# A change to a kernel

A Trainium2 kernel in raw Bass. Each change is traced through the code before it is run; then its result is given, and at the end why.

## The inputs

From the reference program:

~~~python
kernel_name = 'mk_macaron_d4_jaxref_r8_e379b7'
~~~

The reference program's inputs, by name, type and shape:

~~~text
L0_attn_x: float32 [16, 256, 128]
L0_attn_w_qkv: float32 [384, 128]
L0_attn_w_out: float32 [128, 128]
L0_ffn_Wg: float32 [128, 8]
L0_ffn_bg: float32 [8]
L0_ffn_We: float32 [8, 128, 128]
L0_ffn_be: float32 [8, 128]
L1_attn_wq: float32 [128, 128]
L1_attn_bq: float32 [128]
L1_attn_wk: float32 [128, 128]
L1_attn_bk: float32 [128]
L1_attn_wv: float32 [128, 128]
L1_attn_bv: float32 [128]
L1_attn_wo: float32 [128, 128]
L1_attn_bo: float32 [128]
L1_ffn_router_w: float32 [128, 16]
L1_ffn_router_b: float32 [16]
L1_ffn_w_gate: float32 [16, 128, 176]
L1_ffn_w_up: float32 [16, 128, 176]
L1_ffn_w_down: float32 [16, 176, 128]
L1_ffn_sw_gate: float32 [128, 176]
L1_ffn_sw_up: float32 [128, 176]
L1_ffn_sw_down: float32 [176, 128]
L2_attn_Wq: float32 [8, 128, 128]
L2_attn_bq: float32 [8, 128]
L2_attn_Wk: float32 [8, 128, 128]
L2_attn_bk: float32 [8, 128]
L2_attn_Wv: float32 [8, 128, 128]
L2_attn_bv: float32 [8, 128]
L2_attn_Wo: float32 [8, 128, 128]
L2_attn_bo: float32 [8, 128]
L2_attn_g1: float32 [8, 128]
L2_attn_be1: float32 [8, 128]
L2_attn_g2: float32 [8, 128]
L2_attn_be2: float32 [8, 128]
L2_attn_W1: float32 [8, 128, 512]
L2_attn_c1: float32 [8, 512]
L2_attn_W2: float32 [8, 512, 128]
L2_attn_c2: float32 [8, 128]
L2_attn_gf: float32 [128]
L2_attn_bef: float32 [128]
L2_ffn_gate_w: float32 [8, 128]
L2_ffn_gate_b: float32 [8]
L2_ffn_w1: float32 [8, 128, 176]
L2_ffn_b1: float32 [8, 176]
L2_ffn_w3: float32 [8, 128, 176]
L2_ffn_b3: float32 [8, 176]
L2_ffn_w2: float32 [8, 176, 128]
L2_ffn_b2: float32 [8, 128]
L2_ffn_sw1: float32 [128, 176]
L2_ffn_sb1: float32 [176]
L2_ffn_sw3: float32 [128, 176]
L2_ffn_sb3: float32 [176]
L2_ffn_sw2: float32 [176, 128]
L2_ffn_sb2: float32 [128]
L3_attn_Wqkv: float32 [384, 128]
L3_attn_Wout: float32 [128, 128]
L3_ffn_weight: float32 [128, 128]
L3_ffn_bias: float32 [128]
~~~

## The kernel

This version passes the check below. Parts that the changes do not touch are left out, as marked.

~~~python
import concourse.bass as bass
from concourse import mybir
from concourse.alu_op_type import AluOpType as ALU
import numpy as np
F32 = mybir.dt.float32
BF16 = mybir.dt.bfloat16
U32 = mybir.dt.uint32
ACT = mybir.ActivationFunctionType
AX = mybir.AxisListType
P = 128
B, S, D = 16, 256, 128
N = B * S
TPC = 4
CH = TPC * P
NCHUNK = N // CH
G = 2
H, HD = 16, 8
LN_EPS = 1e-5
class Mark:
    def __init__(self, lane, n, before=False):
        self.lane, self.n, self.before = lane, n, before
class Lane:
    def __init__(self, prog, name, eng, unit=1, primed=True):
        self.prog, self.name, self.eng, self.unit, self.primed = prog, name, eng, unit, primed
        self.sem = prog.nc.alloc_semaphore(f"{name}_steps")
        self.n = 0
        self.base = 0
        self.waited = {}
    def done(self, ins):
        ins.then_inc(self.sem, self.unit)
        self.n += 1
        return Mark(self, self.n)
    def need(self, *marks, apart=False):
        for m in marks:
            if m is None:
                continue
            seen = self.waited.get(m.lane.name)
            key = (0 if m.before else 1, m.n)
            if seen is not None and seen >= key:
                continue
            self.waited[m.lane.name] = key
            self.eng.wait_ge(m.lane.sem, m.lane.value(m))
            if apart:
                self.eng.sem_inc(self.prog.apart, 1)
    def value(self, m):
        if self.prog.index is None:
            return self.base + self.unit * m.n
        per = self.prog.steps[self.prog.loop_name].get(self.name, 0)
        assert self.primed or not m.before
        return self.base + self.unit * (self.prog.index * per + (m.n if m.before or not self.primed else per + m.n))
class Program:
    def __init__(self, nc, known):
        self.nc = nc
        self.first_build = known is None
        self.steps, self.tags = ({}, {}) if known is None else known
        self.T = Lane(self, "tensor", nc.tensor)
        self.V = Lane(self, "vector", nc.vector)
        self.A = Lane(self, "scalar", nc.scalar)
        self.G = Lane(self, "gpsimd", nc.gpsimd)
        self.S = Lane(self, "sync", nc.sync)
        self.lanes = [self.T, self.V, self.A, self.G]
        self.apart = nc.alloc_semaphore("waits_apart")
        self.index = None
        self.loop_name = None
    def dma_lane(self, name, eng):
        lane = Lane(self, name, eng, 16, primed=eng is not self.nc.gpsimd)
        self.lanes.append(lane)
        return lane
    def start_section(self):
        self.nc.all_engine_barrier()
        for lane in self.lanes:
            if lane.primed:
                lane.eng.sem_clear(lane.sem)
            lane.n = 0
            lane.waited = {}
        self.S.waited = {}
        self.nc.all_engine_barrier()
    def loop(self, name, count, body):
# ... lines 79 to 82 left out
        if count == 1:
            body(0)
        else:
# ... lines 86 to 89 left out
            with self.nc.Fori(0, count) as i:
# ... lines 91 to 93 left out
        for lane in self.lanes:
            if self.first_build:
                self.steps[name][lane.name] = lane.n
            assert self.steps[name][lane.name] == lane.n
            if lane.unit > 1 and lane.n:
                total = lane.unit * lane.n * (count if count == 1 or not lane.primed else count + 1)
                lane.eng.wait_ge(lane.sem, lane.base + total)
                if not lane.primed:
                    lane.base += total
    def tag(self, name, mark):
        self.tags[(self.loop_name, name)] = (mark.lane.name, mark.n)
        return mark
    def before(self, name):
        lane, n = self.tags.get((self.loop_name, name), ("vector", 0))
# ... lines 108 to 119 stand in the diff
        turn += 1
        if next(program, live) is live:
            live.remove(entry)
        else:
            entry[:3] = clock + pace[min(phase, len(pace) - 1)], turn, phase + 1
class Chip:
    def __init__(self, nc, prog, x_dram, out_dram):
        self.nc, self.prog = nc, prog
        self.T, self.V, self.A, self.G, self.S = prog.T, prog.V, prog.A, prog.G, prog.S
        self.buffers = {}
        self.x = self.sb("x", [P, N // P * D])
        self.bank = [[nc.alloc_psum_tensor(f"bank{g}{k}", [P, CH], F32) for k in range(4)] for g in range(G)]
        self.s_load = nc.alloc_semaphore("loads")
        self.s_store = nc.alloc_semaphore("stores")
        self.loads = 0
        self.last = {}
    def sb(self, name, shape, dtype=F32):
        if name not in self.buffers:
            self.buffers[name] = (self.nc.alloc_sbuf_tensor(name, shape, dtype), list(shape), dtype)
        t, s, d = self.buffers[name]
        assert s == list(shape) and d == dtype, name
        return t
    def quarter(self, g, j):
        return self.sb(f"heads{g}", [P, 4 * CH])[:, j * CH:(j + 1) * CH]
    def load(self, name, dram, dtype=F32):
        t = self.sb(name, list(dram.shape), dtype)
        self.nc.sync.dma_start(t[:, :], dram).then_inc(self.s_load, 16)
        self.loads += 1
        return t
    def latest(self, name):
        return self.last.get(name) or self.prog.before(name)
    def keep(self, name, mark):
        self.last[name] = self.prog.tag(name, mark)
        return mark
    def chunk(self, n):
        return self.x[:, bass.ts(n, TPC * D)]
    def free(self, g):
# ... lines 157 to 166 stand in the diff
def tiles(ap, inner=P):
    return ap.rearrange("p (t d) -> p t d", d=inner)
def load_chunk(c, ci, g, last):
    xc = c.sb(f"xc{g}", [P, CH])
# ... lines 171 to 197 stand in the diff
    return xn, m
def transpose_chunk(c, g, src, ready, bank, name="xnT", scale=None, bias=None):
    T, A, nc = c.T, c.A, c.nc
    dst = c.sb(f"{name}{g}", [P, CH])
    T.need(ready)
    for t in range(TPC):
        m = T.done(nc.tensor.transpose(bank[:, tile(t)], src[:, tile(t)], c.ident[:, :]))
    A.need(m)
    m = A.done(nc.scalar.activation(dst[:, :], bank[:, :], ACT.Identity,
                                    scale=1.0 if scale is None else scale, bias=0.0 if bias is None else bias))
    return dst, m
def router(c, g, xnT, xnT_ready, bank, n_experts, w_router, logit_bias=None, choice_bias=None):
    T, V, A, nc, E = c.T, c.V, c.A, c.nc, n_experts
# ... lines 211 to 213 left out
    wide = lambda ap: ap[:, :].unsqueeze(2).broadcast_to([P, TPC, E])
# ... lines 215 to 219 left out
    for t in range(TPC):
        m = T.done(nc.tensor.matmul(bank[:, t * E:t * E + E], xnT[:, tile(t)], w_router, start=True, stop=True))
    yield
    V.need(m)
    if logit_bias is not None:
        m = V.done(nc.vector.tensor_tensor(by_tile(logits[:, :]), by_tile(bank[:, 0:W]),
                                           logit_bias.unsqueeze(1).broadcast_to([P, TPC, E]), ALU.add))
# ... lines 227 to 234 left out
    m = A.done(nc.scalar.activation(probs[:, :], logits[:, :], ACT.Exp))
    yield
    V.need(m)
    m = V.done(nc.vector.tensor_reduce(row_sum[:, :], by_tile(probs[:, :]), AX.X, ALU.add))
    V.need(m)
    m = V.done(nc.vector.reciprocal(row_sum[:, :], row_sum[:, :]))
    V.need(m)
    m = V.done(nc.vector.tensor_tensor(by_tile(probs[:, :]), by_tile(probs[:, :]), wide(row_sum), ALU.mult))
    ranked = probs
    if choice_bias is not None:
        V.need(m)
        ranked = choice
        m = V.done(nc.vector.tensor_tensor(by_tile(choice[:, :]), by_tile(probs[:, :]),
                                           choice_bias.unsqueeze(1).broadcast_to([P, TPC, E]), ALU.add))
    V.need(m, apart=True)
    for t in range(TPC):
        m = V.done(nc.vector.max(top[:, t * 8:t * 8 + 8], ranked[:, t * E:t * E + E]))
    V.need(m, apart=True)
# ... lines 253 to 258 left out
    for k, hot in enumerate((hot0, hot1)):
        nth = indexf[:, :].rearrange("p (t k) -> p t k", k=8)[:, :, k:k + 1].broadcast_to([P, TPC, E])
        m = V.done(nc.vector.tensor_tensor(by_tile(hot[:, :]), c.expert_ids[:, 0:E].unsqueeze(1).broadcast_to([P, TPC, E]),
                                           nth, ALU.is_equal))
    V.need(m)
    m = V.done(nc.vector.tensor_tensor(hot0[:, :], hot0[:, :], hot1[:, :], ALU.add))
    yield
    return probs, hot0, m
def normalised_weights(c, g, E, probs, chosen, m, eps):
    V, nc = c.V, c.nc
# ... lines 269 to 271 left out
    m = V.done(nc.vector.tensor_tensor(probs[:, :], probs[:, :], chosen[:, :], ALU.mult))
    V.need(m)
    m = V.done(nc.vector.tensor_reduce(row_sum[:, :], by_tile(probs[:, :]), AX.X, ALU.add))
    V.need(m)
    if eps:
        m = V.done(nc.vector.tensor_scalar(row_sum[:, :], row_sum[:, :], eps, None, ALU.add))
        V.need(m)
    m = V.done(nc.vector.reciprocal(row_sum[:, :], row_sum[:, :]))
    V.need(m)
    m = V.done(nc.vector.tensor_tensor(by_tile(probs[:, :]), by_tile(probs[:, :]),
                                       row_sum[:, :].unsqueeze(2).broadcast_to([P, TPC, E]), ALU.mult))
    return m
E0 = 8
def linear_experts(c, ci, g):
    T, V, A, nc = c.T, c.V, c.A, c.nc
    bank = c.bank[g]
    xc, m = load_chunk(c, ci, g, [c.free(g)])
    yield
    xn, m = yield from layer_norm(c, g, xc, m)
    xnT, xnT_ready = transpose_chunk(c, g, xn, m, bank[0])
    yield
    probs, chosen, m = yield from router(c, g, xnT, xnT_ready, bank[1], E0, c.w["L0_Wg"][:, :],
# ... lines 294 to 298 left out
    for t in range(TPC):
        m = T.done(nc.tensor.transpose(bank[1][0:E0, tile(t)], probs[:, t * E0:t * E0 + E0], c.ident[:, :]))
# ... lines 301 to 312 left out
    free = [None] * 4
    turn = {}
    for pair in range(TPC // 2):
        for half in range(2):
            made = {}
            for t in (2 * pair, 2 * pair + 1):
                k = (2 * half + t) % 4
                T.need(free[k])
                made[t] = T.done(nc.tensor.matmul(bank[k][:, :], xnT[:, tile(t)],
                                                  c.w["L0_WeT"][:, half * 512:half * 512 + 512],
                                                  start=True, stop=True))
            yield
            for e in range(4):
                for t in (2 * pair, 2 * pair + 1):
                    k = (2 * half + t) % 4
                    V.need(made[t], turn.get(t))
                    col = t * E0 + half * 4 + e
# ... lines 330 to 339 left out
SCALE = HD ** -0.5
BPC = CH // S
QT = S // P
KV = 2 * P + 1
def project_heads(c, g, xnT, ready, w, name, free=None):
    T, V, nc, bank = c.T, c.V, c.nc, c.bank[g]
    out = c.sb(f"{name}{g}", [P, CH])
    swapped = c.sb(f"swapped{g}", [P, CH])
# ... lines 348 to 355 left out
    free = V.done(nc.vector.tensor_tensor(by_batch(swapped[:, :]), by_batch(bank[1][:, :]), table(1), ALU.mult))
# ... lines 357 to 359 left out
def split_rows(c, g, src, ready):
    Gp, nc = c.G, c.nc
    out = c.sb(f"kv{g}", [P, TPC * KV])
    def split(t, free):
        part = out[:, t % 2 * CH:(t % 2 + 1) * CH]
# ... lines 365 to 369 left out
def softmax_attention(c, ci, g, weights, mask, whole_batch):
    T, V, A, nc = c.T, c.V, c.A, c.nc
    bank = c.bank[g]
    w_q, w_k, w_v, w_o = weights
    xc, m = load_chunk(c, ci, g, [c.free(g)])
    yield
    xn, m = yield from layer_norm(c, g, xc, m)
    xnT, xnT_ready = transpose_chunk(c, g, xn, m, bank[0])
    yield
    q, q_ready, free = yield from project_heads(c, g, xnT, [xnT_ready], w_q, "q")
    k, k_ready, free = yield from project_heads(c, g, xnT, [free], w_k, "k", q_ready)
    k_heads = c.sb(f"heads{g}", [P, 4 * CH])
    A.need(k_ready)
    for j in range(4):
        k_ready = A.done(nc.scalar.activation(k_heads[:, j * CH:(j + 1) * CH], k[:, :], ACT.Copy,
                                              scale=c.w["every_fourth"][:, j:j + 1]))
# ... lines 386 to 394 left out
    exps, expsT = c.sb(f"exps{g}", [P, 4 * S]), c.sb(f"expsT{g}", [P, 4 * S])
# ... lines 396 to 405 left out
    def score(u):
# ... lines 407 to 424 left out
        for a in range(n):
            cols = slice(a * nk * P, (a + 1) * nk * P)
            expd[u] = A.done(nc.scalar.activation(
                exps[:, s * CH + cols.start:s * CH + cols.stop], bank[s][:, cols], ACT.Exp,
                bias=row_max[:, 4 * s + a:4 * s + a + 1], scale=SCALE, accum_out=row_sum[:, 4 * s + a:4 * s + a + 1]))
# ... lines 430 to 440 left out
    def turn(u):
# ... lines 442 to 446 left out
        eng, copy = (A, nc.scalar.copy) if nk > 1 else (V, nc.vector.tensor_copy)
# ... lines 448 to 480 left out
def add_projection(c, ci, g, xc, attT, ready, w_o, bias=None):
    T, V, nc, bank = c.T, c.V, c.nc, c.bank[g]
# ... lines 483 to 501 left out
VW = HD + 1
def feature_map(c, g, bank, ready, bias, neg_bias, bias1, out, tmp):
    A, V, nc = c.A, c.V, c.nc
# ... lines 505 to 509 left out
    return V.done(nc.vector.scalar_tensor_tensor(out=out[:, :], in0=bank[:, :], scalar=bias1, in1=tmp[:, :],
                                                 op0=ALU.add, op1=ALU.max))
def linear_attention(c, ci, g):
    T, V, A, nc = c.T, c.V, c.A, c.nc
    bank = c.bank[g]
    w, cols = c.w["L1_wqkvo"], c.w["L1_cols"]
    xc, m = load_chunk(c, ci, g, [c.free(g)])
    yield
    xn, m = yield from layer_norm(c, g, xc, m)
    xnT, m = transpose_chunk(c, g, xn, m, bank[0])
    yield
    T.need(m)
    q, k, tmp, tmp2 = (c.sb(f"{n}{g}", [P, CH]) for n in ("q", "k", "swapped", "att"))
    v = c.sb(f"values{g}", [P, TPC * H * VW])
    mq = T.done(nc.tensor.matmul(bank[1][:, :], w[:, 0:P], xnT[:, :], start=True, stop=True))
    mk = T.done(nc.tensor.matmul(bank[2][:, :], w[:, P:2 * P], xnT[:, :], start=True, stop=True))
# ... lines 526 to 528 left out
    q_ready = feature_map(c, g, bank[1], mq, cols[:, 0:1], cols[:, 1:2], cols[:, 2:3], q, tmp)
    k_ready = feature_map(c, g, bank[2], mk, cols[:, 3:4], cols[:, 4:5], cols[:, 5:6], k, tmp2)
# ... lines 531 to 539 left out
    for j in range(4):
        qz_ready = A.done(nc.scalar.activation(q_heads[:, j * CH:(j + 1) * CH], q[:, :], ACT.Copy,
                                               scale=c.w["every_fourth"][:, j:j + 1]))
    q_heads = q_heads[:, :].rearrange("p (j n) -> p j n", j=4)
    k_tok, state = c.sb(f"k_tok{g}", [P, BPC * P]), c.sb(f"state{g}", [P, BPC * H * VW])
# ... lines 545 to 558 left out
    att = c.sb(f"att{g}", [P, CH])
    expsT = c.sb(f"expsT{g}", [P, 4 * S])
    den = c.sb(f"inverse{g}", [P, H])
# ... lines 562 to 580 left out
    def weigh_values(u):
# ... lines 582 to 594 left out
        if r == 3:
            sums = bank[2][:, 0:H * VW].rearrange("p (h e) -> p h e", e=VW)
# ... lines 597 to 615 left out
    V, nc, cols = c.V, c.nc, c.w["L1_cols"]
# ... lines 617 to 620 left out
def more_layouts(f, rows):
    half = HD // 2
# ... lines 623 to 638 left out
    col = lambda v: v.reshape(-1, 1)
# ... lines 640 to 653 left out
F = 176
E1, CAPACITY = 16, 640
E2 = 8
def spread_weights(c, g, E, weights, m, bank):
    T, V, A, nc = c.T, c.V, c.A, c.nc
    K = 3 * (E + 1)
# ... lines 660 to 667 left out
    src = weights
    for k in range(3):
        m = V.done(nc.vector.tensor_copy(p4[:, :, k, 0:E], by_tile(src[:, :])))
        V.need(m)
        if k < 2:
            m = V.done(nc.vector.tensor_tensor(by_tile(rest[:, :]), by_tile(src[:, :]), p4[:, :, k, 0:E], ALU.subtract))
            V.need(m)
            src = rest
    yield
    T.need(m, apart=True)
# ... lines 678 to 681 left out
    ready = A.done(nc.scalar.copy(partsT[:, :], bank_bf[0:K, 0:CH]))
    full = c.sb(f"parts_f32_{g}", [K, CH])
    return partsT, full, A.done(nc.scalar.copy(full[:, :], bank_bf[0:K, 0:CH]))
def experts(c, g, E, xnT, partsT, ready, full, hidden, bias):
    T, V, A, nc, bank = c.T, c.V, c.A, c.nc, c.bank[g]
    w = c.w[f"ffn{E}"]
    rows = -(-(E + 1) * F // P)
# ... lines 689 to 696 left out
    read = None
    used = [None, None]
    pending = None
    def down_project(r, m):
        T.need(m)
        for t in range(TPC):
            used[r % 2] = T.done(nc.tensor.matmul(bank[3][:, tile(t)], hids[r % 2][:, tile(t)], down[:, tile(r)],
                                                  start=(r == 0 and t == 0 and not bias), stop=(r == rows - 1),
                                                  skip_group_check=True))
    for r in range(rows):
# ... lines 707 to 716 left out
        read = V.done(nc.vector.tensor_tensor(hid[:, :], act[:, :], bank[2][:, :], ALU.mult))
# ... lines 718 to 722 left out
    A, V, nc = c.A, c.V, c.nc
# ... lines 724 to 732 left out
def product_experts(c, ci, g):
    V, nc = c.V, c.nc
    xc, m = load_chunk(c, ci, g, [c.free(g)])
    yield
    xn, m = yield from layer_norm(c, g, xc, m)
    xnT, ready = transpose_chunk(c, g, xn, m, c.bank[g][0])
# ... lines 739 to 752 left out
HALF = CAPACITY // 2
# ... lines 754 to 756 left out
EXPERTS_WIDTH = max(4 * GATED_WIDTH + G * 4 * CAPACITY, N + 2 * 2100)
def prepare_routing(c):
    nc, V, prog = c.nc, c.V, c.prog
    c.bins = nc.dram_tensor("bins", (SPARE + G * 2 * TPC * P, D), F32, kind="Internal").ap()
# ... lines 761 to 765 left out
    nc.sync.dma_start(c.bins[0:SPARE, :].rearrange("(t p) d -> p t d", p=P),
                      zero[:, :].unsqueeze(1).broadcast_to([P, SPARE // P, D])).then_inc(zeroed, 16)
# ... lines 768 to 773 left out
def count_earlier(c, g, chosen, m, counts, bank):
    T, V, nc, W = c.T, c.V, c.nc, TPC * E1
# ... lines 776 to 781 left out
    T.done(nc.tensor.matmul(bank[:, 0:W], c.w["earlier"][:, :], chosen_bf[:, :], start=True, stop=False,
                            skip_group_check=True))
# ... lines 784 to 795 left out
def choose_rows(c, g, probs, chosen, counts, m):
    V, nc, K = c.V, c.nc, 2 * TPC
# ... lines 798 to 816 left out
    V.done(nc.vector.scalar_tensor_tensor(out=weight, in0=weight, scalar=0.5, in1=within[:, :],
                                          op0=ALU.mult, op1=ALU.mult))
    expert = c.sb(f"indexf{g}", [P, TPC * 8])[:, :].rearrange("p (t k) -> p k t", k=8)[:, 0:2, :]
    for rows in (result_row, place[:, :]):
        rows = rows.rearrange("p (k t) -> p k t", k=2)
# ... lines 822 to 834 left out
    T, V, A, nc, bank = c.T, c.V, c.A, c.nc, c.bank[g]
    T.need(*ready)
    for part, (at, rows) in enumerate(((0, P), (P, F - P))):
# ... lines 838 to 846 left out
def down(c, w, hidden, out, t, first=True):
    T, nc = c.T, c.nc
    T.done(nc.tensor.matmul(out, hidden[0][:, tile(t)], w[:, 2 * F:2 * F + P], start=True, stop=False,
                            skip_group_check=True))
    return T.done(nc.tensor.matmul(out, hidden[1][0:F - P, tile(t)], w[0:F - P, 2 * F + P:2 * F + 2 * P],
                                   start=False, stop=True, skip_group_check=True))
def route_tokens(c, ci, g):
    T, V, Gp, nc, bank = c.T, c.V, c.G, c.nc, c.bank[g]
    xc, m = load_chunk(c, ci, g, [c.free(g)])
    yield
    xn, m = yield from layer_norm(c, g, xc, m)
    xnT, ready = transpose_chunk(c, g, xn, m, bank[0])
# ... lines 859 to 862 left out
    m2 = yield from count_earlier(c, g, chosen, m, counts, bank[2])
# ... lines 864 to 867 left out
    V.need(m, apart=True)
    V.done(nc.vector.tensor_copy(c.routes[:, bass.ts(ci, 4 * TPC)], route[:, :]))
    Gp.need(m, apart=True)
# ... lines 871 to 876 left out
    hidden = [c.quarter(g, k) for k in range(2)]
# ... lines 878 to 890 left out
def expert_buffers(c):
    place, at = c.sb("experts", [P, EXPERTS_WIDTH]), [0]
# ... lines 893 to 898 left out
def fetch_weights(c, n, expert):
    w = expert_buffers(c)[0][n]
    src = c.d["dram_experts"][bass.ds(expert, 1), :, :].rearrange("a p n -> (a p) n")
    return c.keep(f"weights{n}", c.weights_in[n].done(c.nc.sync.dma_start(w, src)))
def fetch_bin(c, g, expert):
    src = c.bins[bass.ds(expert * CAPACITY, CAPACITY), :].rearrange("(t p) d -> p t d", p=P)
    return c.keep(f"bin{g}", c.bin_in[g].done(c.nc.sync.dma_start(tiles(expert_buffers(c)[1][g]), src)))
def run_expert(c, expert, g, n):
    T, V, A, S, nc, bank = c.T, c.V, c.A, c.S, c.nc, c.bank[g]
    weights, bins, binsT, hidden = expert_buffers(c)
    w, rows, rowsT, hidden = weights[n], bins[g], binsT[g], hidden[g]
    T.need(c.latest(f"bin{g}"), c.latest(f"read2_{g}"), c.latest(f"read3_{g}"))
    for t in range(BT):
        to = bank[3][:, tile(t)] if t < 4 else bank[2][:, 0:P]
        m = T.done(nc.tensor.transpose(to, rows[:, tile(t)], c.ident[:, :]))
    S.need(m, apart=True)
# ... lines 915 to 919 left out
    ready = [m, c.latest(f"weights{n}")]
    for h in range(2):
        part = slice(h * HALF, (h + 1) * HALF)
        m = yield from gate_and_up(c, g, w, rowsT[:, part], HALF, [x[:, part] for x in hidden], ready, None)
        ready = [m]
# ... lines 925 to 929 left out
    S.need(m, apart=True)
# ... lines 931 to 934 left out
    m2 = A.done(nc.scalar.copy(rowsT[:, 0:CH], bank[3][:, :]))
    c.keep(f"read2_{g}", m1)
    c.keep(f"read3_{g}", m2)
    S.need(m1, m2, apart=True)
# ... lines 939 to 941 left out
def gather_results(c, ci, g):
    V, Gp, nc = c.V, c.G, c.nc
    K = 2 * TPC
    route, rows = c.sb(f"route{g}", [P, 2 * K]), c.sb(f"bin_row{g}", [P, K], U32)
    V.need(c.free(g), apart=True)
# ... lines 947 to 949 left out
    xc, _ = load_chunk(c, ci, g, [])
    result = [c.sb(f"{name}{g}", [P, CH]) for name in ("q", "k")]
    Gp.need(m, apart=True)
# ... lines 953 to 963 left out
    for t in range(TPC):
        m = V.done(nc.vector.scalar_tensor_tensor(out=result[0][:, tile(t)], in0=result[1][:, tile(t)],
                                                  scalar=route[:, TPC + t:TPC + t + 1],
                                                  in1=result[0][:, tile(t)], op0=ALU.mult, op1=ALU.add))
    V.need(m)
    m = V.done(nc.vector.tensor_tensor(c.chunk(ci), result[0][:, :], xc[:, :], ALU.add))
    c.finish(g, m)
    yield
def routed_experts_stage(c, name):
    prog = c.prog
    c.routes = c.sb("routes", [P, NCHUNK * 4 * TPC])
    prog.start_section()
    c.V.done(c.nc.vector.memset(c.sb("expert_counts", [P, E1])[:, :], 0.0))
    run_chunks(c, name, route_tokens, SCHEDULE["route"])
    def first_loads(_):
        for n in range(2 * G):
            fetch_weights(c, n, n)
        for g in range(G):
            fetch_bin(c, g, g)
    prog.loop(name + "_first_loads", 1, first_loads)
    def four_experts(i):
        c.last = {}
        side_by_side([run_expert(c, i * (2 * G) + n, n % G, n) for n in range(2 * G)], *SCHEDULE["expert"])
    prog.loop(name + "_experts", E1 // (2 * G), four_experts)
    run_chunks(c, name + "_gather", gather_results, SCHEDULE["gather"])
BLOCK = 32
FP6_MAX = 7.5
def quantise(c, name, src, m, n, free):
    V, nc = c.V, c.nc
    W, nb = n * P, n * P // BLOCK
    dst, magic = c.sb(f"{name}", [P, W]), c.sb(f"{name}_magic" if n == 1 else name.replace("att", "q"), [P, W])
    scale = c.sb(f"{name}_scale", [P, nb])
    blocks = lambda ap: ap.rearrange("p (b k) -> p b k", k=BLOCK)
    spread = scale[:, :].unsqueeze(2).broadcast_to([P, nb, BLOCK])
    V.need(m, free)
    m = V.done(nc.vector.tensor_reduce(scale[:, :], blocks(src[:, :]), AX.X, ALU.max, apply_absolute_value=True))
    V.need(m)
    m = V.done(nc.vector.tensor_scalar(scale[:, :], scale[:, :], 1.0 / FP6_MAX, 1e-30, ALU.mult, ALU.max))
    inverse = c.sb(f"{name}_inverse", [P, nb])
    V.need(m)
    m = V.done(nc.vector.reciprocal(inverse[:, :], scale[:, :]))
    V.need(m)
    m = V.done(nc.vector.tensor_tensor(blocks(dst[:, :]), blocks(src[:, :]),
                                       inverse[:, :].unsqueeze(2).broadcast_to([P, nb, BLOCK]), ALU.mult))
# ... lines 1008 to 1012 left out
    m = V.done(nc.vector.tensor_scalar(magic[:, :], magic[:, :], 1.0, 1.5 * 2.0 ** 20, ALU.max, ALU.mult))
    V.need(m)
    m = V.done(nc.vector.tensor_tensor(dst[:, :], dst[:, :], magic[:, :], ALU.add))
# ... lines 1016 to 1019 left out
    m = V.done(nc.vector.tensor_tensor(blocks(dst[:, :]), blocks(dst[:, :]), spread, ALU.mult))
    return dst, m
def setup_quantised_linear(c):
    T, A, nc = c.T, c.A, c.nc
    steps = quantise(c, "weight_q", c.w["L3_weight"], None, 1, None)
    while True:
# ... lines 1026 to 1032 left out
    m = T.done(nc.tensor.transpose(c.bank[0][0][:, 0:P], dst[:, :], c.ident[:, :]))
    A.need(m)
    A.done(nc.scalar.copy(c.weight_qT[:, :], c.bank[0][0][:, 0:P]))
def quantised_linear(c, ci, g):
    T, V, nc, bank = c.T, c.V, c.nc, c.bank[g]
    xc, m = load_chunk(c, ci, g, [c.free(g)])
    yield
    xn, m = yield from layer_norm(c, g, xc, m)
    xq, m = yield from quantise(c, f"att{g}", xn, m, TPC, None)
# ... lines 1042 to 1048 left out
    m = V.done(nc.vector.tensor_tensor(tiles(xn[:, :]), tiles(bank[1][:, :]),
                                       c.w["L3_bias"][:, :].unsqueeze(1).broadcast_to([P, TPC, D]), ALU.add))
    V.need(m)
    m = V.done(nc.vector.scalar_tensor_tensor(out=c.chunk(ci), in0=xn[:, :], scalar=0.5, in1=xc[:, :],
                                              op0=ALU.mult, op1=ALU.add))
    c.finish(g, m)
    yield
SETUPS.update(ffn3a=setup_quantised_linear, ffn3b=setup_quantised_linear)
def expert_layouts(f, rows):
    def chunks(gate, up, down, E):
        n = -(-(E + 1) * F // P)
        pad = n * P - (E + 1) * F
        g, u = (np.pad(np.concatenate(list(a), 1), ((0, 0), (0, pad))).reshape(D, n, P) for a in (gate, up))
        dn = np.pad(np.concatenate(list(down), 0), ((0, pad), (0, 0))).reshape(n, P, D).transpose(1, 0, 2)
        return np.concatenate([np.stack([g, u], 2).reshape(D, -1), dn.reshape(P, -1)], 1)
    def gated(gate, up, down):
        rest = np.pad(down[P:], ((0, 2 * P - F), (0, 0)))
        return np.concatenate([gate, up, down[:P], rest], 1)
# ... lines 1067 to 1070 left out
    def biases(a, shared):
        n = -(-(E2 + 1) * F // P)
        v = np.concatenate([a.reshape(-1), shared])
        return np.pad(v, (0, n * P - v.size)).reshape(n, P).T
    cat = lambda experts, shared: list(experts) + [shared]
    b2 = np.concatenate([f["L2_ffn_b2"], f["L2_ffn_sb2"][None]], 0)
    out = {
        "L1_router": f["L1_ffn_router_w"], "L1_router_b": rows(f["L1_ffn_router_b"]),
        "shared16": gated(f["L1_ffn_sw_gate"], f["L1_ffn_sw_up"], f["L1_ffn_sw_down"]),
        "dram_experts": np.concatenate([np.stack([gated(*(f["L1_ffn_w_" + n][e] for n in ("gate", "up", "down")))
                                                  for e in range(E1)]), np.zeros((4, P, GATED_WIDTH), np.float32)]),
        "spare_rows": (np.arange(2 * TPC)[None, :] * P + np.arange(P)[:, None]),
        "L2_gateT": f["L2_ffn_gate_w"].T, "L2_gate_b": rows(f["L2_ffn_gate_b"]),
        "ffn8": chunks(cat(f["L2_ffn_w1"], f["L2_ffn_sw1"]), cat(f["L2_ffn_w3"], f["L2_ffn_sw3"]),
                       cat(f["L2_ffn_w2"], f["L2_ffn_sw2"]), E2),
        "L2_b13": np.stack([biases(f["L2_ffn_b1"], f["L2_ffn_sb1"]), biases(f["L2_ffn_b3"], f["L2_ffn_sb3"])],
                           2).reshape(P, -1),
        "L2_b2": np.concatenate([b2, b2, b2], 0),
        "selectors8": selectors(E2),
        "earlier": np.arange(P)[:, None] < np.arange(P)[None, :],
        "L3_weight": f["L3_ffn_weight"], "L3_bias": rows(f["L3_ffn_bias"]),
    }
    return {k: np.ascontiguousarray(v, dtype=np.float32) for k, v in out.items()}
# ... lines 1094 to 1230 stand in the diff
    xn, m = yield from layer_norm(c, g, xc, m)
    c.T.need(m)
    for t in range(TPC):
        m = c.T.done(c.nc.tensor.transpose(c.bank[g][0][:, tile(t)], xn[:, tile(t)], c.ident[:, :]))
    c.A.need(m)
    m = c.A.done(c.nc.scalar.copy(c.hT[:, bass.ts(ci, CH)], c.bank[g][0][:, :]))
    c.finish(g, m)
    yield
def leave_encoder(c, ci, g):
    T, V, nc, bank = c.T, c.V, c.nc, c.bank[g]
    h = c.sb(f"xnT{g}", [P, CH])
    V.need(c.free(g))
    m = V.done(nc.vector.tensor_copy(h[:, :], c.hT[:, bass.ts(ci, CH)]))
    xc, mx = load_chunk(c, ci, g, [])
    yield
    T.need(m)
    for t in range(TPC):
        m = T.done(nc.tensor.transpose(bank[0][:, tile(t)], h[:, tile(t)], c.ident[:, :]))
    yield
    xn, m = yield from layer_norm(c, g, bank[0], m)
    gf, bef = (c.w["L2_final"][:, k * D:(k + 1) * D].unsqueeze(1).broadcast_to([P, TPC, D]) for k in range(2))
    V.need(m)
    m = V.done(nc.vector.tensor_tensor(tiles(xn[:, :]), tiles(xn[:, :]), gf, ALU.mult))
    V.need(m)
    m = V.done(nc.vector.tensor_tensor(tiles(xn[:, :]), tiles(xn[:, :]), bef, ALU.add))
    V.need(m, mx)
    m = V.done(nc.vector.tensor_tensor(c.chunk(ci), xn[:, :], xc[:, :], ALU.add))
    c.finish(g, m)
    yield
def encoder_stage(c, name):
    nc = c.nc
    place = c.sb("experts", [P, EXPERTS_WIDTH])
    c.hT = place[:, 0:N]
    wt = [place[:, N + k * LAYER_WIDTH:N + (k + 1) * LAYER_WIDTH] for k in range(2)]
    arrived = [nc.alloc_semaphore(f"layer_weights{k}_arrived") for k in range(2)]
    def fetch(k, layer):
        nc.sync.dma_start(wt[k][:, :], c.d["dram_layers"][bass.ds(layer, 1), :, :].rearrange("a p n -> (a p) n"))\
            .then_inc(arrived[k], 16)
    fetch(0, 0)
    run_chunks(c, "enter", enter_encoder, SCHEDULE["enter"])
    with nc.Fori(0, L2 // 2) as pair:
        for k in range(2):
            nc.sync.wait_ge(arrived[k], 16)
# ... lines 1274 to 1280 stand in the diff
def encoder_layouts(f, rows):
    layers = []
    for n in range(L2):
        a = {k[len("L2_attn_"):]: v[n] for k, v in f.items() if k.startswith("L2_attn_") and v.shape[0] == L2}
# ... lines 1285 to 1291 stand in the diff
    layers.append(np.zeros_like(layers[0]))
    feature = np.arange(P)
    return {
        "dram_layers": np.ascontiguousarray(np.stack(layers), dtype=np.float32),
        "own_head": np.ascontiguousarray(feature[:, None] // HD == feature[None, :] // HD, dtype=np.float32),
        "own_head16": np.ascontiguousarray(feature[:, None] // HD == np.arange(H)[None, :], dtype=np.float32),
        "L2_final": np.concatenate([rows(f["L2_attn_gf"]), rows(f["L2_attn_bef"])], 1),
    }
def constants(c, d):
    G, nc = c.G, c.nc
    c.ident = c.sb("ident", [P, P])
    c.neg_half = c.sb("neg_half", [P, TPC * 4])
    c.expert_ids = c.sb("expert_ids", [P, 16])
    m = G.done(nc.gpsimd.memset(c.ident[:, :], 0.0))
    G.need(m)
# ... lines 1307 to 1312 stand in the diff
    G.need(Mark(G, G.n))
    G.done(nc.gpsimd.tensor_copy(c.ident_bf[:, :], c.ident[:, :]))
    V = c.V
    c.ones_bf = c.sb("ones_bf", [P, P], BF16)
    V.done(nc.vector.memset(c.ones_bf[:, :], 1.0))
SCHEDULE = {
    "ffn0": (0, [1.0]),
    "att0": (2, [1.0]),
    "route": (2, [1.0]),
    "expert": (4, [1.0]),
    "gather": (0, [1.0]),
# ... lines 1324 to 1330 stand in the diff
}
def build(nc, d, out, known, layouts, stages):
    prog = Program(nc, known)
    c = Chip(nc, prog, d["x"], out)
    c.d = d
    nc.sync.dma_start(tiles(c.x[:, :]), d["x"].rearrange("(t p) d -> p t d", p=P)).then_inc(c.s_load, 16)
    c.loads += 1
    c.w = {name: c.load(name, d[name], BF16 if is_bf16 else F32) for name, is_bf16 in layouts}
    for lane in (prog.T, prog.V, prog.A, prog.G):
        lane.eng.wait_ge(c.s_load, 16 * c.loads)
    constants(c, d)
    prepare_routing(c)
    prog.start_section()
# ... lines 1344 to 1357 left out
    for name, stage in every[stages[0]:stages[1]]:
        if name in WHOLE:
            WHOLE[name](c, name)
        else:
            if name in SETUPS:
                prog.start_section()
                SETUPS[name](c)
            run_chunks(c, name, stage, SCHEDULE[name[:4]])
    prog.start_section()
    nc.sync.dma_start(out.rearrange("(t p) d -> p t d", p=P), tiles(c.x[:, :])).then_inc(c.s_store, 16)
    nc.sync.wait_ge(c.s_store, 16)
    return prog.steps, prog.tags
STAGES = (0, 12)
BF16_CONSTANTS = ("masks", "earlier", "selectors8")
def laid_out(a):
    f = {k: np.ascontiguousarray(v) for k, v in a.items()}
    rows = lambda v: np.ascontiguousarray(np.broadcast_to(v.reshape(1, -1), (P, v.size)))
    w = {
        "L0_Wg": f["L0_ffn_Wg"],
        "L0_bg": rows(f["L0_ffn_bg"]),
# ... lines 1378 to 1380 left out
    w.update(more_layouts(f, rows))
    w.update(expert_layouts(f, rows))
    w.update(encoder_layouts(f, rows))
# ... lines 1384 to 1386 left out
def kernel(**inputs):
    import concourse.bacc as bacc
    from concourse.bass_utils import run_bass_kernel_spmd
    arrays = laid_out(inputs)
    x = np.ascontiguousarray(inputs["L0_attn_x"])
    layouts = [(k, v.dtype != np.float32) for k, v in arrays.items() if not k.startswith("dram_")]
    arrays["x"] = x.reshape(N, D)
    known = None
    for _ in range(2):
        nc = bacc.Bacc("TRN2", target_bir_lowering=False, num_devices=1)
        d = {k: nc.dram_tensor(f"in_{k}", v.shape, mybir.dt.from_np(v.dtype), kind="ExternalInput").ap()
             for k, v in arrays.items()}
        out = nc.dram_tensor("out", (N, D), F32, kind="ExternalOutput").ap()
        known = build(nc, d, out, known, layouts, STAGES)
    r = run_bass_kernel_spmd(nc, [{f"in_{k}": v for k, v in arrays.items()}], core_ids=[0])
    return r.results[0]["out"].reshape(x.shape)
~~~

## The check

Each version is built for the chip and then run in the instruction-level simulator with its race detector on. The run must end, and the outputs must be finite and agree with the reference within bounds. A version can fail by a data race, a semaphore race, a deadlock, NaN or inf, wrong values, a read of memory that it has not written, or a refusal by the build. The simulator fills memory that was never written with NaN and refuses most reads of bytes that still belong to an earlier tile.

## Change 1, to the kernel above

~~~diff
--- before.py
+++ after.py
@@ -108,12 +108,12 @@
         if n == 0 or self.index is None:
             return None
         return Mark({x.name: x for x in self.lanes}[lane], n, before=True)
-def side_by_side(programs, offset, pace):
+def side_by_side(programs, offset, pace, groups=G):
     waiting, live, clock, turn = list(programs), [], 0.0, 0
     while waiting or live:
-        while waiting and len(live) < G:
-            begin = clock + (offset if len(live) and len(waiting) == len(programs) - 1 else 0.0)
-            live.append([begin, turn, 0, waiting.pop(0)])
+        while waiting and len(live) < groups:
+            started = len(programs) - len(waiting)
+            live.append([clock if started >= groups else started * offset, turn, 0, waiting.pop(0)])
             turn += 1
         entry = min(live, key=lambda entry: entry[:2])
         clock, _, phase, program = entry
@@ -157,10 +157,10 @@
         return self.last.get(g) or self.prog.before(f"end{g}")
     def finish(self, g, mark):
         self.last[g] = self.prog.tag(f"end{g}", mark)
-def run_chunks(c, name, program, schedule, unroll=4, count=NCHUNK):
+def run_chunks(c, name, program, schedule, unroll=4, count=NCHUNK, groups=G):
     def body(i):
         c.last = {}
-        side_by_side([program(c, i * unroll + n, n % G) for n in range(unroll)], *schedule)
+        side_by_side([program(c, i * unroll + n, n % groups) for n in range(unroll)], *schedule, groups)
     c.prog.loop(name, count // unroll, body)
 def tile(t):
     return slice(t * P, (t + 1) * P)
@@ -171,27 +171,28 @@
     c.V.need(*last)
     copied = c.V.done(c.nc.vector.tensor_copy(xc[:, :], c.chunk(ci)))
     return xc, copied
-def layer_norm(c, g, src, ready, name="ln", out="xn"):
+def layer_norm(c, g, src, ready, xn=None, nt=TPC):
     V, Gp, nc = c.V, c.G, c.nc
     stats = c.sb(f"stats{g}", [P, TPC * 6])
     mean_var = c.sb(f"mean_var{g}", [P, TPC * 2])
     rstd = c.sb(f"rstd{g}", [P, TPC])
-    xn = c.sb(f"{out}{g}", [P, CH])
+    if xn is None:
+        xn = c.sb(f"xn{g}", [P, CH])
     V.need(ready)
-    for t in range(TPC):
+    for t in range(nt):
         m = V.done(nc.vector.bn_stats(stats[:, t * 6:t * 6 + 6], src[:, tile(t)]))
     V.need(m, apart=True)
-    for t in range(TPC):
+    for t in range(nt):
         m = V.done(nc.vector.bn_aggr(mean_var[:, t * 2:t * 2 + 2], stats[:, t * 6:t * 6 + 6]))
     yield
     Gp.need(m, apart=True)
-    var = tiles(mean_var[:, :], 2)[:, :, 1]
-    m = Gp.done(nc.gpsimd.tensor_scalar(rstd[:, :], var, LN_EPS, None, ALU.add))
+    var = tiles(mean_var[:, 0:2 * nt], 2)[:, :, 1]
+    m = Gp.done(nc.gpsimd.tensor_scalar(rstd[:, 0:nt], var, LN_EPS, None, ALU.add))
     Gp.need(m)
-    m = Gp.done(nc.gpsimd.tensor_tensor(rstd[:, :], rstd[:, :], c.neg_half[:, 0:TPC], ALU.pow))
-    yield
-    V.need(m)
-    for t in range(TPC):
+    m = Gp.done(nc.gpsimd.tensor_tensor(rstd[:, 0:nt], rstd[:, 0:nt], c.neg_half[:, 0:nt], ALU.pow))
+    yield
+    V.need(m)
+    for t in range(nt):
         m = V.done(nc.vector.tensor_scalar(xn[:, tile(t)], src[:, tile(t)], mean_var[:, t * 2:t * 2 + 1],
                                            rstd[:, t:t + 1], ALU.subtract, ALU.mult))
     yield
@@ -1094,137 +1095,135 @@
 L2, FF = 8, 512
 NF = FF // P
 LAYER = {"wq": P, "wkv": 2 * P, "wo": P, "w1": FF, "w2": FF, "bkv": 2 * P,
-         "bq": 1, "bo": 1, "g1": 1, "be1": 1, "c2": 1, "g2": 1, "be2": 1, "c1": NF}
+         "bq": 1, "bq1": 1, "bo": 1, "g1": 1, "be1": 1, "c2": 1, "g2": 1, "be2": 1, "c1": NF}
 LAYER_AT = {}
 for _name, _width in LAYER.items():
     LAYER_AT[_name] = (sum(LAYER[n] for n in LAYER_AT), _width)
 LAYER_WIDTH = sum(LAYER.values())
 ST = P + H
-def positive(c, g, tmp, t, ready, out, free=None):
-    A, V, nc = c.A, c.V, c.nc
-    V.need(ready, free)
-    shaped = tiles(tmp[:, :]) if len(t.shape) == 3 else tmp[:, :]
-    m = V.done(nc.vector.tensor_scalar(shaped, t, 0.0, None, ALU.min))
+def start_layer(c, wt):
+    V, nc = c.V, c.nc
+    w = {n: wt[:, a:a + width] for n, (a, width) in LAYER_AT.items()}
+    V.done(nc.vector.tensor_scalar(w["bq1"], w["bq1"], 1.0, None, ALU.add))
+    V.done(nc.vector.tensor_scalar(w["bkv"][:, 0:P], w["bkv"][:, 0:P], 1.0, None, ALU.add))
+def encoder_layer(c, batch, g, wt):
+    T, V, A, nc = c.T, c.V, c.A, c.nc
+    pair, half = g // 2, g % 2
+    low, high = slice(0, S), slice(S, 2 * S)
+    bank = c.bank[pair][2 * half:2 * half + 2]
+    w = {n: wt[:, a:a + width] for n, (a, width) in LAYER_AT.items()}
+    hT = c.hT[:, bass.ts(batch, S)]
+    def mine(name, width=CH):
+        return c.sb(f"{name}{pair}", [P, width])[:, half * width // 2:(half + 1) * width // 2]
+    def quarter(j):
+        return c.quarter(pair, j)[:, half * S:(half + 1) * S]
+    h, h_bo, q, k, kv = mine("xc"), quarter(0), mine("q"), mine("k"), mine("kv", TPC * KV)
+    V.need(c.free(g))
+    m = V.done(nc.vector.tensor_copy(h, hT))
+    m2 = V.done(nc.vector.tensor_scalar(h_bo, hT, w["bo"], None, ALU.add))
+    yield
+    T.need(m)
+    mq = T.done(nc.tensor.matmul(bank[0][:, low], w["wq"], h, start=True, stop=True))
+    yield
+    for t in range(QT):
+        mkv = T.done(nc.tensor.matmul(bank[1][:, t * 2 * P:(t + 1) * 2 * P], h[:, tile(t)], w["wkv"],
+                                      start=True, stop=True))
+    yield
+    q1, exp_q, exp_k = mine("swapped"), quarter(2), quarter(3)
+    A.need(mq, m2)
+    A.done(nc.scalar.activation(q1, bank[0][:, low], ACT.Identity, bias=w["bq1"]))
+    mq = A.done(nc.scalar.activation(exp_q, bank[0][:, low], ACT.Exp, bias=w["bq"]))
+    kv3 = kv.rearrange("p (t n) -> p t n", t=QT)
+    V.need(mkv)
+    V.done(nc.vector.memset(kv3[:, :, 2 * P:KV], 1.0))
+    kv_read = V.done(nc.vector.tensor_tensor(kv3[:, :, 0:2 * P], bank[1][:, :].rearrange("p (t n) -> p t n", t=QT),
+                                             w["bkv"].unsqueeze(1).broadcast_to([P, QT, 2 * P]), ALU.add))
+    yield
+    A.need(kv_read)
+    mk = A.done(nc.scalar.activation(tiles(exp_k), kv3[:, :, 0:P], ACT.Exp, bias=c.neg_one[:, :]))
+    yield
+    V.need(mq)
+    q_ready = V.done(nc.vector.scalar_tensor_tensor(out=q, in0=exp_q, scalar=1.0, in1=q1, op0=ALU.min, op1=ALU.max))
+    V.need(mk)
+    k_ready = V.done(nc.vector.scalar_tensor_tensor(out=tiles(k), in0=tiles(exp_k), scalar=1.0, in1=kv3[:, :, 0:P],
+                                                    op0=ALU.min, op1=ALU.max))
+    yield
+    T.need(q_ready, k_ready)
+    for t in range(QT):
+        m = T.done(nc.tensor.matmul(bank[0][:, S:S + P + 1], k[:, tile(t)], kv[:, t * KV + P:(t + 1) * KV],
+                                    start=(t == 0), stop=(t == QT - 1)))
+    yield
+    state = mine("encoder_state", 2 * ST)
+    V.need(m)
+    V.done(nc.vector.tensor_tensor(state[:, 0:P], bank[0][:, S:S + P], c.w["own_head"][:, :], ALU.mult))
+    m = V.done(nc.vector.tensor_scalar(state[:, P:ST], c.w["own_head16"][:, :], bank[0][:, S + P:S + P + 1], None,
+                                       ALU.mult))
+    yield
+    T.need(m)
+    for t in range(QT):
+        m = T.done(nc.tensor.matmul(bank[1][:, t * ST:(t + 1) * ST], q[:, tile(t)], state, start=True, stop=True))
+    yield
+    den, att_tok = mine("den", TPC * H), quarter(2)
+    sums = bank[1][:, 0:QT * ST].rearrange("p (t n) -> p t n", t=QT)
+    V.need(m)
+    m = V.done(nc.vector.tensor_scalar(den.rearrange("p (t h) -> p t h", t=QT), sums[:, :, P:ST], 1e-6, None, ALU.add))
+    V.need(m)
+    m = V.done(nc.vector.reciprocal(den, den))
+    V.need(m)
+    for t in range(QT):
+        m = V.done(nc.vector.tensor_tensor(
+            att_tok[:, tile(t)].rearrange("p (h d) -> p h d", d=HD), sums[:, t, 0:P].rearrange("p (h d) -> p h d", d=HD),
+            den[:, t * H:(t + 1) * H].unsqueeze(2).broadcast_to([P, H, HD]), ALU.mult))
+    yield
+    att = mine("att")
+    T.need(m)
+    for t in range(QT):
+        m = T.done(nc.tensor.transpose(bank[0][:, tile(t)], att_tok[:, tile(t)], c.ident[:, :]))
     A.need(m)
-    m = A.done(nc.scalar.activation(tmp[:, :], tmp[:, :], ACT.Exp))
-    yield
-    V.need(m)
-    return V.done(nc.vector.scalar_tensor_tensor(out=out[:, :], in0=t, scalar=1.0, in1=shaped,
-                                                 op0=ALU.add, op1=ALU.max))
-def encoder_layer(c, ci, g, wt):
-    T, V, A, nc, bank = c.T, c.V, c.A, c.nc, c.bank[g]
-    w = {n: wt[:, a:a + width] for n, (a, width) in LAYER_AT.items()}
-    hT = c.hT[:, bass.ts(ci, CH)]
-    f32 = lambda name, width=CH: c.sb(f"{name}{g}", [P, width])
-    h, h_bo, q, k, kv = f32("xc"), c.quarter(g, 0), f32("q"), f32("k"), f32("kv", TPC * KV)
-    V.need(c.free(g))
-    m = V.done(nc.vector.tensor_copy(h[:, :], hT))
-    m2 = V.done(nc.vector.tensor_scalar(h_bo[:, :], hT, w["bo"], None, ALU.add))
-    yield
-    T.need(m)
-    mq = T.done(nc.tensor.matmul(bank[0][:, :], w["wq"], h[:, :], start=True, stop=True))
-    yield
-    for t in range(TPC):
-        mkv = T.done(nc.tensor.matmul(bank[1 + t // 2][:, (t % 2) * 256:(t % 2) * 256 + 256], h[:, tile(t)], w["wkv"],
-                                      start=True, stop=True))
-    yield
-    A.need(mq, m2)
-    t_q = f32("swapped")
-    mq = A.done(nc.scalar.activation(t_q[:, :], bank[0][:, :], ACT.Identity, bias=w["bq"]))
-    kv3 = kv[:, :].rearrange("p (t n) -> p t n", t=TPC)
-    V.need(mkv)
-    m = V.done(nc.vector.memset(kv3[:, :, 2 * P:KV], 1.0))
+    m = A.done(nc.scalar.copy(att, bank[0][:, low]))
+    yield
+    T.need(m)
+    for t in range(QT):
+        T.done(nc.tensor.matmul(bank[1][:, tile(t)], att[:, tile(t)], w["wo"], start=True, stop=False))
+        m = T.done(nc.tensor.matmul(bank[1][:, tile(t)], h_bo[:, tile(t)], c.ident[:, :], start=False, stop=True))
+    yield
+    xn, m = yield from layer_norm(c, g, bank[1], m, mine("xn"), QT)
+    h1, h1_c2 = mine("xnT"), quarter(1)
+    T.need(m)
+    for t in range(QT):
+        m = T.done(nc.tensor.transpose(bank[0][:, tile(t)], xn[:, tile(t)], c.ident[:, :]))
+    A.need(m)
+    m = A.done(nc.scalar.activation(h1, bank[0][:, low], ACT.Identity, scale=w["g1"], bias=w["be1"]))
+    yield
+    V.need(m)
+    m2 = V.done(nc.vector.tensor_scalar(h1_c2, h1, w["c2"], None, ALU.add))
+    T.need(m)
+    hidden = [mine(name, 4 * S)[:, part] for name in ("exps", "expsT") for part in (low, high)]
+    made = []
     for b in range(2):
-        kv_read = V.done(nc.vector.tensor_tensor(kv3[:, 2 * b:2 * b + 2, 0:2 * P],
-                                                 bank[1 + b][:, :].rearrange("p (t n) -> p t n", t=2),
-                                                 w["bkv"].unsqueeze(1).broadcast_to([P, 2, 2 * P]), ALU.add))
-    yield
-    q_ready = yield from positive(c, g, c.quarter(g, 2), t_q[:, :], mq, q)
-    k_ready = yield from positive(c, g, c.quarter(g, 3), kv3[:, :, 0:P], kv_read, KView(k))
-    T.need(k_ready)
-    for b in range(BPC):
-        for t in range(QT):
-            m = T.done(nc.tensor.matmul(bank[3][:, b * 256:b * 256 + P + 1], k[:, tile(b * QT + t)],
-                                        kv[:, (b * QT + t) * KV + P:(b * QT + t + 1) * KV],
-                                        start=(t == 0), stop=(t == QT - 1)))
-    yield
-    state = f32("encoder_state", BPC * ST)
-    V.need(m)
-    own, own16 = c.w["own_head"], c.w["own_head16"]
-    for b in range(BPC):
-        V.done(nc.vector.tensor_tensor(state[:, b * ST:b * ST + P], bank[3][:, b * 256:b * 256 + P], own[:, :], ALU.mult))
-        m = V.done(nc.vector.tensor_scalar(state[:, b * ST + P:(b + 1) * ST], own16[:, :],
-                                           bank[3][:, b * 256 + P:b * 256 + P + 1], None, ALU.mult))
-    yield
-    T.need(m, q_ready, kv_read)
-    for t in range(TPC):
-        b = t // QT
-        m = T.done(nc.tensor.matmul(bank[1 + t // 2][:, t % 2 * ST:(t % 2 + 1) * ST], q[:, tile(t)],
-                                    state[:, b * ST:(b + 1) * ST], start=True, stop=True))
-    yield
-    den, att_tok = c.sb(f"den{g}", [P, TPC * H]), c.quarter(g, 2)
-    V.need(m)
-    for b in range(2):
-        sums = bank[1 + b][:, 0:2 * ST].rearrange("p (t n) -> p t n", t=2)
-        m = V.done(nc.vector.tensor_scalar(den[:, b * 2 * H:(b + 1) * 2 * H].rearrange("p (t h) -> p t h", t=2),
-                                           sums[:, :, P:ST], 1e-6, None, ALU.add))
-    V.need(m)
-    m = V.done(nc.vector.reciprocal(den[:, :], den[:, :]))
-    V.need(m)
-    for t in range(TPC):
-        num = bank[1 + t // 2][:, t % 2 * ST:t % 2 * ST + P]
-        m = V.done(nc.vector.tensor_tensor(
-            att_tok[:, tile(t)].rearrange("p (h d) -> p h d", d=HD), num.rearrange("p (h d) -> p h d", d=HD),
-            den[:, t * H:(t + 1) * H].unsqueeze(2).broadcast_to([P, H, HD]), ALU.mult))
-    yield
-    att, m = transpose_chunk(c, g, att_tok, m, bank[0], "att")
-    yield
-    T.need(m)
-    for t in range(TPC):
-        T.done(nc.tensor.matmul(bank[3][:, tile(t)], att[:, tile(t)], w["wo"], start=True, stop=False))
-        m = T.done(nc.tensor.matmul(bank[3][:, tile(t)], h_bo[:, tile(t)], c.ident[:, :], start=False, stop=True))
-    yield
-    xn, m = yield from layer_norm(c, g, bank[3], m)
-    h1, m = transpose_chunk(c, g, xn, m, bank[0], "xnT", scale=w["g1"], bias=w["be1"])
-    yield
-    h1_c2 = c.quarter(g, 1)
-    V.need(m)
-    m2 = V.done(nc.vector.tensor_scalar(h1_c2[:, :], h1[:, :], w["c2"], None, ALU.add))
-    T.need(m)
-    hidden = [f32(name, 4 * S)[:, half * CH:(half + 1) * CH] for name in ("exps", "expsT") for half in range(2)]
-    made = []
-    read = {}
-    for n in range(NF):
-        b = (1, 2, 0, 1)[n]
-        if b in read:
-            T.need(read[b])
-        m = T.done(nc.tensor.matmul(bank[b][:, :], w["w1"][:, tile(n)], h1[:, :], start=True, stop=True))
+        for n, part in ((2 * b, low), (2 * b + 1, high)):
+            m = T.done(nc.tensor.matmul(bank[b][:, part], w["w1"][:, tile(n)], h1, start=True, stop=True))
         A.need(m)
-        read[b] = A.done(nc.scalar.activation(hidden[n], bank[b][:, :], ACT.Gelu, bias=w["c1"][:, n:n + 1]))
-        made.append(read[b])
+        for n, part in ((2 * b, low), (2 * b + 1, high)):
+            made.append(A.done(nc.scalar.activation(hidden[n], bank[b][:, part], ACT.Gelu, bias=w["c1"][:, n:n + 1])))
         yield
-    T.need(m2)
-    for t in range(TPC):
-        T.done(nc.tensor.matmul(bank[3][:, tile(t)], h1_c2[:, tile(t)], c.ident[:, :], start=True, stop=False,
-                                skip_group_check=True))
+    T.need(m2, made[1])
+    for t in range(QT):
+        to = bank[0][:, S + t * P:S + (t + 1) * P]
+        T.done(nc.tensor.matmul(to, h1_c2[:, tile(t)], c.ident[:, :], start=True, stop=False, skip_group_check=True))
         for n in range(NF):
             T.need(made[n])
-            m = T.done(nc.tensor.matmul(bank[3][:, tile(t)], hidden[n][:, tile(t)], w["w2"][:, tile(n)],
+            m = T.done(nc.tensor.matmul(to, hidden[n][:, tile(t)], w["w2"][:, tile(n)],
                                         start=False, stop=(n == NF - 1), skip_group_check=True))
         yield
-    xn, m = yield from layer_norm(c, g, bank[3], m)
-    T.need(m)
-    for t in range(TPC):
-        m = T.done(nc.tensor.transpose(bank[0][:, tile(t)], xn[:, tile(t)], c.ident[:, :]))
+    xn, m = yield from layer_norm(c, g, bank[0][:, high], m, mine("xn"), QT)
+    T.need(m)
+    for t in range(QT):
+        m = T.done(nc.tensor.transpose(bank[1][:, tile(t)], xn[:, tile(t)], c.ident[:, :]))
     A.need(m)
-    m = A.done(nc.scalar.activation(hT, bank[0][:, :], ACT.Identity, scale=w["g2"], bias=w["be2"]))
+    m = A.done(nc.scalar.activation(hT, bank[1][:, low], ACT.Identity, scale=w["g2"], bias=w["be2"]))
     c.finish(g, m)
     yield
-class KView:
-    def __init__(self, k):
-        self.k = k
-    def __getitem__(self, at):
-        return tiles(self.k[:, :])
 def enter_encoder(c, ci, g):
     xc, m = load_chunk(c, ci, g, [c.free(g)])
     yield
@@ -1274,7 +1273,10 @@
             c.prog.start_section()
             nc.sync.sem_clear(arrived[k])
             fetch(1 - k, pair * 2 + (k + 1))
-            run_chunks(c, f"layer{k}", lambda c, ci, g, k=k: encoder_layer(c, ci, g, wt[k]), SCHEDULE["layer"], NCHUNK)
+            start_layer(c, wt[k])
+            c.prog.start_section()
+            run_chunks(c, f"layer{k}", lambda c, batch, g, k=k: encoder_layer(c, batch, g, wt[k]), SCHEDULE["layer"],
+                       B, B, 2 * G)
     nc.sync.wait_ge(arrived[0], 16)
     run_chunks(c, "leave", leave_encoder, SCHEDULE["leave"])
 WHOLE = {"att2": encoder_stage, "ffn1a": routed_experts_stage, "ffn1b": routed_experts_stage}
@@ -1285,7 +1287,7 @@
         col = lambda v: v.reshape(-1, P).T
         part = {"wq": a["Wq"], "wkv": np.concatenate([a["Wk"], a["Wv"]], 1), "wo": a["Wo"], "w1": a["W1"],
                 "w2": a["W2"].reshape(NF, P, D).transpose(1, 0, 2).reshape(P, -1),
-                "bkv": rows(np.concatenate([a["bk"], a["bv"]])), "bq": col(a["bq"]), "bo": col(a["bo"]),
+                "bkv": rows(np.concatenate([a["bk"], a["bv"]])), "bq": col(a["bq"]), "bq1": col(a["bq"]), "bo": col(a["bo"]),
                 "g1": col(a["g1"]), "be1": col(a["be1"]), "c2": col(a["c2"]), "g2": col(a["g2"]),
                 "be2": col(a["be2"]), "c1": col(a["c1"])}
         layers.append(np.concatenate([part[k] for k in LAYER], 1))
@@ -1307,6 +1309,8 @@
     G.done(nc.gpsimd.affine_select(out=c.ident[:, :], in_=c.ident[:, :], compare_op=ALU.not_equal, fill=1.0, base=0,
                                    pattern=[[-1, P]], channel_multiplier=1))
     G.done(nc.gpsimd.memset(c.neg_half[:, :], -0.5))
+    c.neg_one = c.sb("neg_one", [P, 1])
+    G.done(nc.gpsimd.memset(c.neg_one[:, :], -1.0))
     G.done(nc.gpsimd.iota(c.expert_ids[:, :], [[1, 16]], base=0, channel_multiplier=0,
                           allow_small_or_imprecise_dtypes=True))
     c.ident_bf = c.sb("ident_bf", [P, P], BF16)
@@ -1324,7 +1328,7 @@
     "att1": (0, [1.0]),
     "ffn2": (2, [1.0]),
     "enter": (0, [1.0]),
-    "layer": (0, [1.0]),
+    "layer": (2, [1]),
     "leave": (0, [1.0]),
     "ffn3": (0, [1.0]),
     "att3": (2, [1.0]),
~~~

### Trace

1. Hunks in diff order.
 - `side_by_side` takes `groups`; start times become `started * offset` for the first `groups` programs and `clock` afterwards.
 - `run_chunks` takes `groups` and maps program n to group `n % groups`.
 - `layer_norm` drops `name`/`out` and takes `xn` and `nt`; it touches `stats`, `mean_var`, `rstd` per g.
 - `LAYER` gains `bq1`. `start_layer` is new and writes `bq1` and `bkv[:, 0:P]`.
 - `encoder_layer` now handles one batch (256 columns) on two PSUM banks and on half of each pair's buffers. `positive` and `KView` go.
 - `encoder_stage` adds `start_layer`, one more section, and `B, B, 2 * G`.
 - Layouts gain `bq1`; constants gain `neg_one`; the "layer" schedule becomes `(2, [1])`.

2. Scheduler. For G=2 the old code delayed only the second program by `offset`; the new code gives starts 0 and offset, the same. With 4 groups the starts are 0, 2, 4, 6. Can program 4 (g=0) be traced before program 0 has called `finish`? All programs have the same number of yields and pace 1, so program 0 ends first. Program 4 is then appended at that clock, and program 1 ends 2 later, letting in program 5 (g=1). The last, 15, takes g=3 after 11. `c.free(g)` therefore finds the mark of n-4. `count // unroll` is 16 // 16 = 1, so the body runs with static indices and every wait names an already traced mark: no cycle.

3. Shapes. `mine(name, width)` keeps full buffer widths, so the `c.sb` assertion holds: `xc`, `q`, `k`, `swapped`, `att`, `xn`, `xnT` at 512; `kv` at 4*257=1028, half 514 = 2*257; `encoder_state` at 2*144=288, half 144; `den` at 64, half 32; `exps`/`expsT` at 1024, half 512, cut in two 256 parts. `half * width // 2` gives 0 and width/2. Quarters give columns 0:256 and 256:512. The halves are contiguous and disjoint. `stats2`, `stats3` and their siblings are new names, about 288 bytes a partition in all; too little to sum for.

4. Layer weights. The width is 128+256+128+512+512+256 = 1792, plus eight single columns, plus 4 = 1804. Two copies make 3608, below the 4200 reserved after N. `part` has `bq1`, so the concatenation finds every key, and the zero layer follows the shape.

5. `start_layer`. Who orders it against the DMA and the readers? Sync waits `arrived[k]`, then `c.prog.start_section()` has barriers on both sides; V then writes `wt[k]`. `fetch(1 - k, ...)` writes only the other copy. The second `start_section` puts barriers between V's writes and the readers. Its clear after an outstanding `V.done` has the same form as `SETUPS[name](c)` or constants followed by a section; the barrier's body is not printed. The two V writes touch disjoint columns. Each layer is refetched before its next increment, so +1 is applied once.

6. Feature map. q1 = x+bq+1, exp_q = exp(x+bq), q = max(min(exp,1), q1). For positive x this is x+1, for negative exp(x) ≥ x+1: right. For k, `bkv[:, 0:P]` holds bk+1 and the bias -1 from `neg_one` restores it under Exp; the V half is unchanged. `neg_one` is written by GpSimd in constants before a section. Exp now sees unclamped inputs; overflow would need arguments near 88, improbable for projections of normalised rows.

7. Banks, first half. Each group has two banks of its own, so groups cannot collide. In bank 0, T writes low; A reads it twice after `mq`; T next writes 256:385 after `T.need(q_ready, k_ready)`. `q_ready` waited on the second A read, so both reads are over. V reads the state after `V.need(m)`. In bank 1, T writes 512 columns; V reads at `kv_read`; T rewrites 288 columns after the state mark, later on V than `kv_read`. The pointer scalar in PSUM beside an SBUF `in0` is not a second PSUM tensor.

8. RAW within V: `k_ready` reads `kv3`, which V wrote. `V.need(mk)` closes it, as `mk` waited on `kv_read`. The ones column was written before `kv_read` and T waits on later V marks. `den` has a wait before each dependent operation. `att_tok` reuses quarter 2; its reader `q_ready` came earlier on V and its completion is implied by the `den` waits.

9. Banks, middle. Transposes go to bank 0 low after `T.need(m)` on V's last `att_tok` mark; V's state reads precede that. A copies to `att`; T then writes bank 1 low, whose readers of `sums` preceded the same V mark. Each tile has a start/stop pair of two matmuls closed before the next start, so the bank-wide clear of bits stated on the Trainium skill's PSUM page destroys no open sum.

10. Layer norm, nt=2. `var` takes columns 0:4 as [P,2], `neg_half[:, 0:nt]` matches, and `xn` is 256 wide. Both Gp operations are SBUF only. V waits on Gp before the subtraction, and Gp waits on V before overwriting `rstd`, whose V readers preceded that mark. All printed callers use four arguments except the two new ones.

11. MLP. T waits A's `h1`, thus A's read of bank 0 low is over. b=0 writes both halves of bank 0, A reads both after the second matmul. b=1 writes bank 1, last read by V in the layer norm, for which T waited before the transposes. Could T write bank 0 high while A still reads for n=0 or 1? `T.need(m2, made[1])` closes it. The sum for t=0 runs through n=3 before t=1's start. T waits `made[3]`, so bank 1 is free for the last transposes, and the final A read writes `hT`.

12. Reuse at n+4. V waits on the final A mark, which follows T's last transposes and through them V's last norm. `exp_k` is written by A after the new `kv_read`, later than the old `k_ready`. `q1` and `exp_q` follow a new T mark which itself follows the new V copy. `hidden` parts follow new T marks, later than the old down projection. `hT` slices belong to one batch each, and sections separate the layers.

13. Counts. T takes 1+2+2+2+2+4+2+4+10+2 = 31 steps per batch, 496 per layer, against 57*8 = 456 earlier; close in size. `waits_apart` grows but is never waited on; its ceiling is not stated.

14. Weighing. No fault was found. The riskiest new access is the down projection into the upper half of bank 0 while gelu reads that bank, closed by `T.need(m2, made[1])`. Remaining doubt lies in the unprinted loop and barrier lines. The forecast is a pass.

Verdict before the run: it passes the check (chance of passing: 88 in 100).

### Result

The version passed the check.

## Why change 1 passed

A near version failed with a data race:

~~~text
PsumBankConflict: PSUM bank conflict (core 0): PE WRITE(bank00) and the earlier Activation READ(bank00) both use PSUM bank 0, partitions 0-31, and nothing orders them: the earlier instruction is Activation instruction #1394 and engine PE is only synchronized with Activation instructions through #1393.
Prior Instruction I-17082 : ACT Activation wait:S[tensor_steps]>=51 out=[dt.float32@exps0_set:[[1024, 128], [1, 256]]] in=[dt.float32@bank00_set+256:[[512, 128], [1, 256]], dt.float32@experts_set+5896:[[8296, 128], [1, 1]], 1, 0] func=ActivationFunctionType.Gelu  update:S[scalar_steps]++1
[cut]
~~~

From that version to this one:

~~~diff
--- before.py
+++ after.py
@@ -1201,11 +1201,12 @@
     hidden = [mine(name, 4 * S)[:, part] for name in ("exps", "expsT") for part in (low, high)]
     made = []
-    for n, to in enumerate((bank[0][:, high], bank[1][:, high], bank[0][:, low], bank[1][:, low])):
-        m = T.done(nc.tensor.matmul(to, w["w1"][:, tile(n)], h1, start=True, stop=True))
+    for b in range(2):
+        for n, part in ((2 * b, low), (2 * b + 1, high)):
+            m = T.done(nc.tensor.matmul(bank[b][:, part], w["w1"][:, tile(n)], h1, start=True, stop=True))
         A.need(m)
-        made.append(A.done(nc.scalar.activation(hidden[n], to, ACT.Gelu, bias=w["c1"][:, n:n + 1])))
-        if n % 2:
-            yield
-    T.need(m2, made[0])
+        for n, part in ((2 * b, low), (2 * b + 1, high)):
+            made.append(A.done(nc.scalar.activation(hidden[n], bank[b][:, part], ACT.Gelu, bias=w["c1"][:, n:n + 1])))
+        yield
+    T.need(m2, made[1])
     for t in range(QT):
         to = bank[0][:, S + t * P:S + (t + 1) * P]
~~~

The easiest place to break is the MLP part of `encoder_layer`, where gelu reads one half of a bank while the tensor engine wants the other half.

The near version sent n=0 to `bank[0][:, high]` and n=2 to `bank[0][:, low]`. No `T.need` that covers gelu n=0 stood between it and the n=2 matmul. The message shows an Activation Gelu reading `bank00_set+256` into `exps0_set`, with its bias at `experts_set+5896`. That is 4096+1800, column 0 of `c1`, hence n=0. Its number is #1394, and PE is synchronised only through #1393. The PE write is not identified; it is likely the n=2 matmul. The halves are different bytes, but the message states the rule by bank and partitions. The Trainium skill's PSUM page likewise says that disjoint columns of one bank and quadrant collide.

Now both matmuls of `bank[b]` are issued before either gelu. `A.need(m)` on the second one holds both reads back until both writes are complete. The next tensor write to bank 0 is the down projection, behind `T.need(m2, made[1])`, the later of the two reads. Bank 1 is next written by the last transposes, after `T.need(made[n])` has reached n=3.

The trace in hindsight. The forecast was right. Step 11 decided it: it asked about bank 0 high being written "while A still reads for n=0 or 1" and closed that with `made[1]`. It also noted that A reads both halves after the second matmul, which is the ordering that the near version lacked.

Recounted: 31 tensor steps per batch, 496 per layer against 456, 288 new bytes, layer width 1804 and two copies 3608. The message's 8296 and 5896 agree with that layout.

Steps 2, 5 and 13 leaned on unprinted loop or barrier lines, or on an unstated ceiling. The pass settles these doubts for the simulator only. A run on the chip is not run.

To carry over. When a change packs two matmul outputs into the halves of one PSUM bank, check for every tensor write to either half that it is ordered after all earlier reads of that bank in the same quadrants, disjoint columns included.
